# A change to a kernel

A Trainium2 kernel in raw Bass. Each change is traced through the code before it is run; then its result is given, and at the end why.

## The inputs

From the reference program:

~~~python
kernel_name = 'mk_adj_preln_d1_adj_256_b18c82'
_drawn_inputs = setup_inputs
def setup_inputs(seed: int = 0):
    np.random.seed(seed)
    _w = jnp.asarray
    def _rec_inputs():
        import jax
        import jax.numpy as jnp
        _gk = jax.random.key(seed)
        x = -0.000929 + 1 * jax.random.normal(jax.random.fold_in(_gk, 1), (8192, 256), jnp.float32)
        _w = (1.0 + jnp.arange(8192, dtype=jnp.float32)) ** -0.5
        _w = _w / _w.mean()
        _pij = jnp.clip(0.00195312 * _w[:, None] * _w[None, :], 0.0, 1.0)
        _a = jax.random.uniform(jax.random.fold_in(_gk, 2), (8192, 8192)) < _pij
        _a = jnp.logical_or(_a, jnp.eye(8192, dtype=bool))
        _af = _a.astype(jnp.float32)
        _af = _af * jax.random.uniform(jax.random.fold_in(_gk, 3), (8192, 8192), jnp.float32, 0.05, 1)
        adj = _af
        return x, adj
    x, adj = _rec_inputs()
    def _L0_gnn_setup():
        import jax, jax.numpy as jnp
        import numpy as np
        N = 4096
        IN = 256
        H = 8
        D = 32
        ALPHA = 0.2
        key = jax.random.key(seed)
        ks = jax.random.split(key, 9)
        xav = lambda k, sh: jax.random.normal(k, sh, jnp.float32) * np.float32(np.sqrt(2.0 / (sh[0] + sh[-1])))
        return {'x': jax.random.normal(ks[0], (N, IN), jnp.float32), 'adj_matrix': jax.random.uniform(ks[1], (N, N), jnp.float32), 'W': xav(ks[2], (H * D, IN)), 'We': xav(ks[3], (H, 1)), 'be': jnp.zeros((H,), jnp.float32), 'a_src': xav(ks[4], (H, D)), 'a_dst': xav(ks[5], (H, D)), 'Wr': xav(ks[6], (H * D, IN)), 'br': jnp.zeros((H * D,), jnp.float32)}
    _L0_gnn_all = _L0_gnn_setup()
    _L0_gnn_in = {k: v for k, v in _L0_gnn_all.items() if k in ('W', 'We', 'be', 'a_src', 'a_dst', 'Wr', 'br', )}
    del _L0_gnn_all
    return {
        "x": x,
        "adj": adj,
        "L0_gnn_W": _L0_gnn_in["W"],
        "L0_gnn_We": _L0_gnn_in["We"],
        "L0_gnn_be": _L0_gnn_in["be"],
        "L0_gnn_a_src": _L0_gnn_in["a_src"],
        "L0_gnn_a_dst": _L0_gnn_in["a_dst"],
        "L0_gnn_Wr": _L0_gnn_in["Wr"],
        "L0_gnn_br": _L0_gnn_in["br"],
    }
def setup_inputs(seed=0):
    import zlib
    import numpy as np
    out = dict(_drawn_inputs(seed))
    spreads = {'L0_gnn_be': (0.0, 2.0), 'L0_gnn_br': (0.0, 0.1)}
    factors = {'L0_gnn_We': 2.95, 'L0_gnn_a_src': 2.996}
    for name, (base, spread) in spreads.items():
        noise = np.random.default_rng([zlib.crc32(name.encode()), seed]).standard_normal(out[name].shape)
        drawn = base * np.exp(spread * noise) if base else spread * noise
        out[name] = jnp.asarray(drawn.astype(out[name].dtype))
    for name, factor in factors.items():
        out[name] = (out[name] * factor).astype(out[name].dtype)
    return out
~~~

## The kernel

This version passes the check below. Parts that the changes do not touch are left out, as marked.

~~~python
from contextlib import ExitStack
import numpy as np
import concourse.bass as bass
from concourse import mybir
ALU = mybir.AluOpType
ACT = mybir.ActivationFunctionType
F32 = mybir.dt.float32
U32 = mybir.dt.uint32
I32 = mybir.dt.int32
AX_X = mybir.AxisListType.X
P = 128
N = 8192
IN = 256
H = 8
D = 32
HD = H * D
TILES = N // P
UNITS = TILES // 2
ROW = HD + H
ALPHA = 0.2
EPS = 1e-5
NEG = -1e30
# ... lines 23 to 33 stand in the diff
        bounds.append(max(bounds[-1] + 8, int(round(N * (s / n) ** 2))))
    return bounds
def gat_kernel(nc, x, adj, W, We, be, a_src, a_dst, Wr, br, out):
    table = nc.dram_tensor("table", (N + PAD, ROW), F32, kind="Internal").ap()
# ... lines 38 to 43 stand in the diff
            return ctx.enter_context(nc.semaphore(name))
        banks = ctx.enter_context(nc.psum_tensor("banks", [P, 8, 512], F32))
        ps_hnT = banks[:, 0:2, :].rearrange("p u (b n) -> p u b n", b=2)
        ps_hd = banks[:, 2:6, 0:ROW + H].rearrange("p (u b) n -> p u b n", u=2)
        ps_dst = banks[:, 2:6, 384:512].rearrange("p (u b) n -> p u b n", u=2)
        ps_res = banks[:, 6:8, :].rearrange("p u (b n) -> p u b n", b=2)
# ... lines 50 to 56 stand in the diff
        w_all = sb("w_all", [P, 2, 528])
        eps = sb("eps", [P, 1])
# ... lines 59 to 86 stand in the diff
        rsum = sb("rsum", [P, H])
        rinv = sb("rinv", [P, H])
        res_sb = sb("res_sb", [P, 2, HD])
        out_sb = sb("out_sb", [P, 2, HD])
        gflat = gath[:, :, :].rearrange("p k r -> p (k r)")
        at = [0]
# ... lines 93 to 108 left out
        assert at[0] <= GSLOTS * ROW
        bias_m = gflat[:, 0:N]
        dst_bc = gflat[:, N:2 * N]
# ... lines 112 to 141 stand in the diff
        @block.sync
        def _(sp):
            sp.dma_start(w_sb, W.rearrange("(q p) n -> p q n", p=P)).then_inc(S["w_in"], 16)
            sp.dma_start(wr_sb, Wr.rearrange("(q p) n -> p q n", p=P)).then_inc(S["w_in"], 16)
            sp.dma_start(brow[:, :], br.rearrange("(a n) -> a n", a=1)).then_inc(S["small_in"], 16)
            sp.dma_start(be_all[:, :], be.partition_broadcast(P)).then_inc(S["small_in"], 16)
            sp.dma_start(we_all[:, :], We.rearrange("h a -> (h a)").partition_broadcast(P)).then_inc(S["small_in"], 16)
            sp.wait_ge(S["blk_zero"], 1)
            for q in range(2):
                for r in range(4):
                    h = 4 * q + r
                    for o, a in ((0, a_dst), (H, a_src)):
                        sp.dma_start(a_blk[D * r:D * r + D, q, o + h:o + h + 1],
                                     a[h, :].rearrange("(d a) -> d a", a=1)).then_inc(S["blk_in"], 16)
            with sp.Fori(0, UNITS // 4) as i:
                for q in range(4):
# ... lines 158 to 187 stand in the diff
                    sp.dma_start(dres[:, :], resid[bass.ts(t, P), :]).then_inc(S["d_res"], 16)
                    with sp.Fori(0, H // 2) as hp:
                        for b in range(2):
                            g = n * H + hp * 2 + b
# ... lines 192 to 202 stand in the diff
            pool.memset(eps[:, :], EPS).then_inc(S["eps_set"], 1)
            pool.memset(a_blk, 0.0).then_inc(S["blk_zero"], 1)
            pool.memset(flags[:, :], 1.0).then_inc(S["flag_init"], 1)
            for n, base in seg_base.items():
                bounds = segments(n)
                for s in range(n):
                    last = pool.memset(base[:, 8 * s:8 * s + 8], float(bounds[s] + PAD))
            last.then_inc(S["base_set"], 1)
            pool.wait_ge(S["ones_set"], 1)
            pool.affine_select(out=ident[:, :], in_=ones[:, :], compare_op=ALU.is_equal, fill=0.0,
                               base=0, pattern=[[-1, P]], channel_multiplier=1).then_inc(S["ident_set"], 1)
            with pool.Fori(0, UNITS // 2) as i:
                for q in range(2):
                    u = 2 * i + q
                    pool.wait_ge(S["hd_copied"], u + 1)
                    pool.dma_start(by_unit(table[PAD:, :], u), hd_sb[:, q, :, 0:ROW]).then_inc(S[f"hd_out{q}"], 16)
# ... lines 219 to 225 left out
                    pool.wait_ge(S[f"{q}{b}"], 16 * (UNITS // 2))
            pool.memset(gflat, 0.0).then_inc(S["gath_zero"], 1)
# ... lines 228 to 262 stand in the diff
            for c in range(2):
                dve.wait_ge(S["wt_done"], c + 1)
                v.tensor_copy(w_all[:, c, 0:HD], ps_w[:, 0:HD])
                v.tensor_copy(w_all[:, c, 272:528], ps_w[:, HD:2 * HD])
                v.tensor_copy(w_all[:, c, HD:HD + 16], ps_w2[:, 0:16]).then_inc(S["wt_copied"], 1)
            dve.sem_inc(S["x_free"], 4)
            dve.wait_ge(S["small_in"], 48)
            def normalize(u, q):
                i = u // 4 if isinstance(u, int) else u >> 2
                dve.wait_ge(S[f"x_in{q}"], 16 * i + 16)
                for b in range(2):
                    last = v.bn_stats(stat[:, q, b, :], x_sb[:, q, b, :])
                last.then_inc(S["bn_done"], 1)
                hold(dve, S["bn_done"], u + 1)
                for b in range(2):
                    last = v.bn_aggr(mv[:, q, b, :], stat[:, q, b, :])
# ... lines 279 to 284 left out
                for b in range(2):
                    last = v.tensor_scalar(hn[:, q % 2, b, :], x_sb[:, q, b, :], mv[:, q, b, 0:1],
                                           rstd[:, q, b:b + 1], ALU.subtract, ALU.mult)
                last.then_inc(S["hn_done"], 1)
            def add_biases(u, q):
# ... lines 290 to 299 left out
                dve.sem_inc(S["x_free"], 1)
# ... lines 301 to 308 left out
            for u in range(UNITS - 2, UNITS):
                add_biases(u, u % 4)
# ... lines 311 to 342 stand in the diff
                vb = val8[:, 0:VN].bitcast(U32)
                v.scalar_tensor_tensor(out=key_lo[:, 0:VN], in0=vb, scalar=LOW, in1=idx8[:, 0:VN],
# ... lines 345 to 410 stand in the diff
                                ).then_inc(S["z_ready"], 1)
                dve.wait_ge(S["exped"], c + 1)
                v.tensor_reduce(rsum[:, :], prob[:, 0:K * H].rearrange("p (k h) -> p h k", h=H), AX_X, ALU.add
                                ).then_inc(S["summed_p"], 1)
                dve.wait_ge(S["summed_p"], c + 1)
                v.reciprocal(rinv[:, :], rsum[:, :]).then_inc(S["recip"], 1)
                dve.wait_ge(S["recip"], c + 1)
                prv = prob[:, 0:K * H].rearrange("p (k h) -> p k h", h=H)
# ... lines 419 to 454 stand in the diff
                    hold(dve, S["d_mask"], n + 1)
                    def finish(g, h, b):
# ... lines 457 to 463 stand in the diff
                    def scores(g, h, b):
                        dve.wait_ge(S["d_dst"], g * 16 + 16)
                        dve.wait_ge(S["d_pv"], g + 1)
                        v.scalar_tensor_tensor(out=u_sb[b], in0=a_t, scalar=we_all[:, bass.ds(h, 1)], in1=dst_bc,
                                               op0=ALU.mult, op1=ALU.add).then_inc(S["d_u1"], 1)
                        hold(dve, S["d_u1"], g + 2)
                        v.tensor_tensor_reduce(u_sb[b], u_sb[b], bias_m, 1.0, -3e38, ALU.add, ALU.max,
                                               umax[:, b:b + 1]).then_inc(S["d_u2"], 1)
                        dve.wait_ge(S["d_u2"], g + 1)
                        v.tensor_tensor(ushift[:, b:b + 1], umax[:, b:b + 1],
                                        s_all[:, bass.ds(t, 1), bass.ds(h, 1)].rearrange("p a h -> p (a h)"),
                                        ALU.add).then_inc(S["d_m1"], 1)
                        dve.wait_ge(S["d_m1"], g + 1)
# ... lines 477 to 499 left out
                    leak(G + 7, 7, 1)
# ... lines 501 to 506 stand in the diff
            act.wait_ge(S["eps_set"], 1)
# ... lines 508 to 513 left out
            def copies(u, q):
                act.wait_ge(S["proj_done"], u + 1)
                if not isinstance(u, int) or u >= 2:
                    half = u // 2 if isinstance(u, int) else u >> 1
                    act.wait_ge(S[f"hd_out{q % 2}"], half * 16)
# ... lines 519 to 539 left out
            for b in range(2):
# ... lines 541 to 583 stand in the diff
                        s.activation(u_sb[b], u_sb[b], ACT.Identity,
                                     bias=s_all[:, bass.ds(t, 1), bass.ds(h, 1)].rearrange("p a h -> p (a h)")
                                     ).then_inc(S["d_src"], 1)
                    def head(g, h, b, last):
                        act.wait_ge(S["d_leak"], g + 1)
                        s.activation(u_sb[b], u_sb[b], ACT.Exp, bias=nmax[:, b:b + 1],
                                     accum_out=uden[:, b:b + 1]).then_inc(S["d_exp"], 1)
                        for q in range(16):
                            if q == 10 and not last:
                                add_source(g + 1, h + 1, 1 - b)
# ... lines 594 to 599 stand in the diff
                        for b in range(2):
                            head(G + hp * 2 + b, hp * 2 + b, b, False)
# ... lines 602 to 604 left out
                    act.dma_start(out[bass.ts(t, P), :], dout[:, :]).then_inc(S["d_out"], 16)
# ... lines 606 to 611 stand in the diff
            pe.wait_ge(S["ident_set"], 1)
            pe.wait_ge(S["w_in"], 32)
            pe.wait_ge(S["blk_in"], 16 * 16)
            for c in range(2):
# ... lines 616 to 620 left out
                for q in range(2):
                    last = m.matmul(ps_w2[:, 0:16], w_sb[:, q, c * P:(c + 1) * P], a_blk[:, q, :],
# ... lines 623 to 626 left out
            def turn(u, q):
                pe.wait_ge(S["hn_done"], u + 1)
                for b in range(2):
                    for c in range(2):
                        last = m.transpose(ps_hnT[:, q % 2, b, c * P:(c + 1) * P],
                                           hn[:, q % 2, b, c * P:(c + 1) * P], ident[:, :])
                last.then_inc(S["hnT_ps"], 1)
            def maps(u, q):
# ... lines 635 to 639 left out
                for b in range(2):
# ... lines 641 to 649 left out
                    last = m.matmul(ps_res[:, q, b, :], ones[0:1, :], brow[:, :], start=False, stop=True)
                last.then_inc(S["proj_done"], 1)
# ... lines 652 to 655 left out
            with pe.Fori(1, UNITS // 4) as i:
                for q in range(4):
# ... lines 658 to 676 stand in the diff
            m.matmul(ps_flag_row[0:1, 0:TILES], flagT[:, :], ident[0:TILES, 0:TILES], start=True, stop=True
                     ).then_inc(S["fl_row"], 1)
            pe.sem_inc(S["d_pv"], 2)
# ... lines 680 to 701 stand in the diff
                                for r in range(4):
                                    last = m.transpose(ps_pt[:, q % 2, r * P:(r + 1) * P],
                                                       u_sb[b][:, (4 * q + r) * P:(4 * q + r + 1) * P], ident[:, :])
                                last.then_inc(S["d_tr"], 1)
                                if q:
                                    weighted(q - 1)
# ... lines 708 to 714 stand in the diff
    import numpy as _np
# ... lines 716 to 720 left out
    for name in _INS:
        a = _np.ascontiguousarray(inputs[name])
        arrays[f"in_{name}_dram"] = a
        args.append(nc.dram_tensor(f"in_{name}_dram", a.shape, _mybir.dt.from_np(a.dtype), kind="ExternalInput").ap())
    for i, (shape, dtype) in enumerate(_OUTS):
        dt = _mybir.dt.from_np(_np.dtype(dtype))
        args.append(nc.dram_tensor(f"out_{i}_dram", shape, dt, kind="ExternalOutput").ap())
# ... lines 728 to 731 left out
~~~

## The check

Each version is built for the chip and then run in the instruction-level simulator with its race detector on. The run must end, and the outputs must be finite and agree with the reference within bounds. A version can fail by a data race, a semaphore race, a deadlock, NaN or inf, wrong values, a read of memory that it has not written, or a refusal by the build. The simulator fills memory that was never written with NaN and refuses most reads of bytes that still belong to an earlier tile. The race detector takes semaphore waits and drains, with what follows from them, as order. Queue order serves between TensorE's matmuls and transposes, except in the row-tile case below; on another engine it does not order a compute instruction's write after an earlier compute instruction's read, whatever the distance. It also counts as data races, when nothing orders them, two engines on one PSUM bank and 32-partition quadrant, reads included; two matmuls from different row tiles of one tiling mode into one bank and quadrant; and two Pool instructions in which different Q7 cores both read or both write the same 16 partitions, the cores being counted from each operand's start partition. A wait on an engine's compute instruction covers its earlier compute instructions. Most reads of SBUF or PSUM bytes last written under another tensor's name are refused, padding included.

## Change 1, to the kernel above

~~~diff
--- before.py
+++ after.py
@@ -23,11 +23,34 @@
 PAD = 64
 JBITS = 17
 LOW = (1 << JBITS) - 1
-GSLOTS = 96
-FIRST = 2
-PHASES = [(2, 4, 64, 48), (4, 8, 56, 48), (8, 16, 40, 24), (16, 32, 32, 16), (32, 64, 24, 16)]
-KMAX = max(p[2] for p in PHASES)
+GSLOTS = 94
+FIRST = 1
+PHASES = [(1, 2, 75, 96), (2, 3, 63, 48), (3, 4, 60, 48), (4, 5, 52, 48), (5, 6, 46, 48), (6, 7, 44, 48),
+          (7, 8, 42, 48), (8, 16, 38, 24), (16, 24, 31, 16), (24, 32, 28, 16), (32, 56, 23, 16), (56, 64, 21, 16)]
+KMAX = 8 * (max(p[2] for p in PHASES) // 8 + 1)
 VMAX = 8 * max(p[3] for p in PHASES)
+ACT_SLOTS = 8
+GROUP = 8
+class Phase:
+    def __init__(self, spec, landed):
+        self.t0, self.t1, self.K, self.segs = spec
+        self.n = self.t1 - self.t0
+        self.c0 = self.t0 - FIRST
+        self.rounds = self.K // 8 + 1
+        self.single = self.K > GSLOTS // 2
+        self.landed = landed
+        self.loop = self.n > 1
+    def slot0(self, b):
+        return 0 if self.single else b * (GSLOTS // 2)
+def plan():
+    landed, phases = [0, 0], []
+    for spec in PHASES:
+        ph = Phase(spec, list(landed))
+        assert ph.n == 1 or ph.n % 2 == 0
+        for c in range(ph.c0, ph.c0 + ph.n):
+            landed[c % 2] += 16 * ph.K
+        phases.append(ph)
+    return phases
 def segments(n):
     bounds = [0]
     for s in range(1, n + 1):
@@ -38,6 +61,7 @@
     resid = nc.dram_tensor("resid", (N, HD), F32, kind="Internal").ap()
     dst_rows = nc.dram_tensor("dst_rows", (H, N), F32, kind="Internal").ap()
     with ExitStack() as ctx:
+        phases = plan()
         def sb(name, shape, dt=F32):
             return ctx.enter_context(nc.sbuf_tensor(name, shape, dt))
         def sem(name):
@@ -50,7 +74,8 @@
         ps_w, ps_w2 = banks[:, 6, :], banks[:, 7, :]
         ps_sum = banks[:, 0:2, 0:HD]
         ps_pt = banks[:, 2:4, :]
-        ps_out = banks[:, 4:6, 0:D]
+        ps_acc = banks[0:D, 4:6, 0:P]
+        ps_out = banks[:, 4:6, 256:256 + D]
         ps_flag, ps_flag_row = banks[:, 6, :], banks[:, 7, :]
         ident = sb("ident", [P, P])
         ones = sb("ones", [P, P])
@@ -59,28 +84,24 @@
         brow = sb("brow", [1, HD])
         be_all = sb("be_all", [P, H])
         we_all = sb("we_all", [P, H])
-        seg_base = {n: sb(f"seg_base{n}", [P, n * 8]) for n in sorted({p[3] for p in PHASES})}
+        seg_base = {n: sb(f"seg_base{n}", [P, n * 8]) for n in sorted({ph.segs for ph in phases})}
         s_all = sb("s_all", [P, TILES, H])
         flags = sb("flags", [P, TILES])
         flagT = sb("flagT", [TILES, 1])
         flag_row = sb("flag_row", [1, TILES], I32)
+        group_row = sb("group_row", [1, TILES // GROUP], I32)
         adj_sb = sb("adj_sb", [P, 2, N])
         gath = sb("gath", [P, GSLOTS, ROW])
-        val8 = sb("val8", [P, VMAX])
-        idx8 = sb("idx8", [P, VMAX], U32)
-        jpad = sb("jpad", [P, VMAX], U32)
-        key_lo = sb("key_lo", [P, VMAX], U32)
-        key_hi = sb("key_hi", [P, VMAX], U32)
-        slot_lo = sb("slot_lo", [P, KMAX], U32)
-        slot_hi = sb("slot_hi", [P, KMAX], U32)
-        jcol = sb("jcol", [P, KMAX], U32)
-        far = sb("far", [P, KMAX])
+        work = sb("work", [P, 5 * VMAX + 4 * KMAX])
+        val8, idx8, jpad, key_lo, key_hi = (work[:, i * VMAX:(i + 1) * VMAX] for i in range(5))
+        idx8, jpad, key_lo, key_hi = (w.bitcast(U32) for w in (idx8, jpad, key_lo, key_hi))
+        slot_lo, slot_hi, jcol, far = (work[:, 5 * VMAX + i * KMAX:5 * VMAX + (i + 1) * KMAX] for i in range(4))
+        slot_lo, slot_hi, jcol = (w.bitcast(U32) for w in (slot_lo, slot_hi, jcol))
         offs = sb("offs", [P, 2, KMAX], U32)
-        aval = sb("aval", [P, KMAX], U32)
+        aval = sb("aval", [P, 2, KMAX], U32)
         ahi = sb("ahi", [P, KMAX], U32)
-        off_mask = sb("off_mask", [P, KMAX])
+        off_mask = sb("off_mask", [P, 2, KMAX])
         pre = sb("pre", [P, 2, KMAX * H])
-        z = sb("z", [P, KMAX * H])
         prob = sb("prob", [P, KMAX * H])
         flag8 = sb("flag8", [P, 1])
         rmax = sb("rmax", [P, H])
@@ -112,30 +133,43 @@
         u_sb = [adj_sb[:, 1, :], gflat[:, 2 * N:3 * N]]
         a_t = adj_sb[:, 0, :]
         pt_sb = pre[:, :, 0:512]
-        h_sb = sb("h_sb", [P, TILES * D])
+        ot_sb = sb("ot_sb", [D, 2, P])
+        h_sb = [work[:, 0:TILES * D], work[:, TILES * D:2 * TILES * D]]
         umax = sb("umax", [P, 2])
         ushift = sb("ushift", [P, 2])
         uleak = sb("uleak", [P, 2])
         nmax = sb("nmax", [P, 2])
         uden = sb("uden", [P, 2])
         urec = sb("urec", [P, 2])
-        dres = sb("dres", [P, HD])
-        dout = sb("dout", [P, HD])
+        dres = prob[:, 0:HD]
+        dout = prob[:, HD:2 * HD]
         S = {n: sem(n) for n in (
             "ones_set", "held", "ident_set", "blk_zero", "blk_in", "w_in", "small_in", "wt_done", "wt_copied",
             "x_in0", "x_in1", "x_in2", "x_in3", "x_free", "bn_done", "mv_done", "sd_done", "eps_set", "rstd_done", "hn_done", "hnT_ps", "hnT_done",
             "proj_done", "hd_copied", "dst_copied", "s_done", "res_done",
             "hd_out0", "hd_out1", "res_out0", "res_out1", "dst_out0", "dst_out1", "gath_zero", "pad_out", "base_set",
             "adj_in0", "adj_in1", "maxed", "scanned", "jadd", "jshift", "keyed", "masked_keys", "sorted_",
-            "dec1", "dec2", "dec3", "decoded", "az1", "az2", "pre_done", "offs_ready", "flag_a", "flag_b",
+            "dec1", "dec2", "decoded", "az1", "az2", "pre_done", "flag_a", "flag_b",
             "gath_in0", "gath_in1", "z1", "z2", "z3", "z_ready", "exped", "summed_p", "recip", "normed",
             "weighted", "tile_sum", "out_copied", "out_st0", "out_st1", "res_in0", "res_in1",
-            "fl_t", "fl_max", "fl_row", "fl_ready", "flag_init",
-            "d_adj", "d_free", "d_mask", "d_dst", "d_h", "d_u1", "d_u2", "d_m1", "d_m2", "d_m", "d_leak", "d_src", "d_exp",
+            "fl_t", "fl_max", "fl_row", "fl_ready", "gr_ready", "act_weighted", "flag_init",
+            "d_adj", "d_free", "d_mask", "d_dst", "d_h0", "d_h1", "d_acc", "d_ot", "d_oT", "d_u1", "d_u2", "d_m1", "d_m2", "d_m", "d_leak", "d_src", "d_exp",
             "d_tr", "d_ev", "d_used", "d_pv", "d_rec", "d_fin", "d_res", "d_out")}
         def hold(eng, semaphore, value):
             eng.wait_ge(semaphore, value)
             eng.sem_inc(S["held"], 1)
+        def flagged_tiles(eng, body):
+            with eng.Fori(0, TILES // GROUP) as gr:
+                some = eng.value_load(group_row[0:1, bass.ds(gr, 1)], min_val=0, max_val=1)
+                with eng.If(some > 0):
+                    with eng.Fori(0, GROUP) as r:
+                        t = gr * GROUP + r
+                        flag = eng.value_load(flag_row[0:1, bass.ds(t, 1)], min_val=0, max_val=1)
+                        with eng.If(flag > 0):
+                            body(eng, t)
+        def dve_parts(K):
+            n = K - ACT_SLOTS
+            return [(0, (n + 1) // 2), ((n + 1) // 2, n)]
         load_adj = lambda t: adj[bass.ts(t, P), :]
         by_unit = lambda a, u: a[bass.ts(u, 2 * P), :].rearrange("(b p) n -> p b n", p=P)
         block = ctx.enter_context(nc.Block())
@@ -158,30 +192,25 @@
                     u = 4 * i + q
                     sp.wait_ge(S["x_free"], u + 1)
                     sp.dma_start(x_sb[:, q, :, :], by_unit(x, u)).then_inc(S[f"x_in{q}"], 16)
-            c = 0
-            for t0, t1, K, NS in PHASES:
-                def load(t, c, b):
+            for ph in phases:
+                def load(j):
+                    t, c = j + ph.t0, j + ph.c0
+                    b = (ph.c0 + (j if isinstance(j, int) else parity)) % 2
+                    if not isinstance(c, int) or c >= 2:
+                        sp.wait_ge(S["scanned"], c - 1)
                     sp.dma_start(adj_sb[:, b, :], load_adj(t)).then_inc(S[f"adj_in{b}"], 16)
-                if t0 == FIRST:
-                    for t in range(t0, t1):
-                        if c >= 2:
-                            sp.wait_ge(S["scanned"], c - 1)
-                        load(t, c, t % 2)
-                        c += 1
+                if not ph.loop:
+                    load(0)
                 else:
-                    with sp.Fori(0, (t1 - t0) // 2) as i:
-                        for b in range(2):
-                            sp.wait_ge(S["scanned"], 2 * i + (c + b - 1))
-                            load(2 * i + (t0 + b), c, b)
-                    c += t1 - t0
+                    with sp.Fori(0, ph.n // 2) as i:
+                        for parity in range(2):
+                            load(2 * i + parity)
             sp.sem_inc(S["d_free"], 1)
             sp.sem_inc(S["d_u1"], 1)
             done = sp.alloc_register("dense_sp")
             sp.reg_mov(done, 0)
-            sp.wait_ge(S["fl_ready"], 1)
-            with sp.Fori(0, TILES) as t:
-                flag = sp.value_load(flag_row[0:1, bass.ds(t, 1)], min_val=0, max_val=1)
-                with sp.If(flag > 0):
+            sp.wait_ge(S["gr_ready"], 1)
+            def dense_tile(sp, t):
                     n = sp.snap(done)
                     sp.wait_ge(S["d_free"], n + 1)
                     sp.dma_start(a_t, load_adj(t)).then_inc(S["d_adj"], 16)
@@ -192,11 +221,12 @@
                             h = hp * 2 + b
                             sp.wait_ge(S["d_u1"], g + 1)
                             sp.dma_start(dst_bc, dst_rows[bass.ds(h, 1), :].partition_broadcast(P)[:, 0, :]).then_inc(S["d_dst"], 16)
-                            sp.wait_ge(S["d_pv"], g + 2)
-                            sp.dma_start(h_sb[:, :].rearrange("p (c d) -> p c d", d=D),
+                            sp.wait_ge(S["d_pv"], g + 1)
+                            sp.dma_start(h_sb[b][:, :].rearrange("p (c d) -> p c d", d=D),
                                          table[PAD:, :].rearrange("(c p) r -> p c r", p=P)[:, :, bass.ts(h, D)]
-                                         ).then_inc(S["d_h"], 16)
+                                         ).then_inc(S[f"d_h{b}"], 16)
                     sp.reg_add(done, done, 1)
+            flagged_tiles(sp, dense_tile)
         @block.gpsimd
         def _(pool):
             pool.memset(ones[:, :], 1.0).then_inc(S["ones_set"], 1)
@@ -228,35 +258,37 @@
             pool.wait_ge(S["gath_zero"], 1)
             pool.dma_start(table[0:PAD, :], gath[0:PAD, 0, :]).then_inc(S["pad_out"], 16)
             pool.wait_ge(S["pad_out"], 16)
-            c = 0
-            single = False
-            for t0, t1, K, NS in PHASES:
-                if single and K <= GSLOTS // 2:
-                    pool.wait_ge(S["tile_sum"], c)
-                single = K > GSLOTS // 2
-                def gather(i):
-                    for b in range(2):
-                        if not isinstance(i, int) or c + b:
-                            pool.wait_ge(S["tile_sum"], 2 * i + (c + b - (0 if single else 1)))
-                        hold(pool, S["offs_ready"], 2 * i + (c + b + 1))
-                        g0 = 0 if single else b * (GSLOTS // 2)
-                        for k in range(K):
-                            pool.indirect_dma_start(
-                                gath[:, g0 + k, :], None, table[:, :],
-                                bass.IndirectOffsetOnAxis(ap=offs[:, b, k:k + 1], axis=0),
-                                bounds_check=N + PAD - 1, oob_is_err=False).then_inc(S[f"gath_in{b}"], 16)
-                if t1 - t0 == 2:
-                    gather(0)
+            def gather(ph, j, b, after_single):
+                c, t, K = j + ph.c0, j + ph.t0, ph.K
+                pool.wait_ge(S["decoded"], c + 1)
+                pv = pre[:, b, 0:K * H].rearrange("p (k h) -> p k h", h=H)
+                g = nc.gpsimd
+                g.tensor_tensor(pv, aval[:, b, 0:K].bitcast(F32).unsqueeze(2).to_broadcast([P, K, H]),
+                                we_all[:, :].unsqueeze(1).to_broadcast([P, K, H]), ALU.mult).then_inc(S["az1"], 1)
+                pool.wait_ge(S["az1"], c + 1)
+                g.tensor_tensor(pv, pv, s_all[:, bass.ds(t, 1), :].to_broadcast([P, K, H]), ALU.add
+                                ).then_inc(S["az2"], 1)
+                pool.wait_ge(S["az2"], c + 1)
+                g.tensor_tensor(pv, pv, off_mask[:, b, 0:K].unsqueeze(2).to_broadcast([P, K, H]), ALU.add
+                                ).then_inc(S["pre_done"], 1)
+                behind = 0 if ph.single or after_single else 1
+                if not isinstance(c, int) or c - behind > 0:
+                    hold(pool, S["tile_sum"], c - behind)
+                for k in range(K):
+                    pool.indirect_dma_start(
+                        gath[:, ph.slot0(b) + k, :], None, table[:, :],
+                        bass.IndirectOffsetOnAxis(ap=offs[:, b, k:k + 1], axis=0),
+                        bounds_check=N + PAD - 1, oob_is_err=False).then_inc(S[f"gath_in{b}"], 16)
+            was_single = [False, False]
+            for ph in phases:
+                if not ph.loop:
+                    gather(ph, 0, ph.c0 % 2, was_single[1])
                 else:
-                    with pool.Fori(0, (t1 - t0) // 2) as i:
-                        gather(i)
-                c += t1 - t0
-        def gather_counts():
-            base, at = [], 0
-            for t0, t1, K, NS in PHASES:
-                base.append(at)
-                at += (t1 - t0) // 2 * 16 * K
-            return base
+                    assert not any(was_single) and not ph.single
+                    with pool.Fori(0, ph.n // 2) as i:
+                        for q in range(2):
+                            gather(ph, 2 * i + q, (ph.c0 + q) % 2, False)
+                was_single = [was_single[1], ph.single]
         @block.vector
         def _(dve):
             v = nc.vector
@@ -311,32 +343,35 @@
             dve.wait_ge(S["base_set"], 1)
             dve.wait_ge(S["flag_init"], 1)
             dve.wait_ge(S["s_done"], UNITS)
-            bases = gather_counts()
-            rounds_before = []
-            r = 0
-            for t0, t1, K, NS in PHASES:
-                rounds_before.append(r)
-                r += (t1 - t0) * (2 * (K // 8))
-            def scan(ph, j, b):
-                t0, t1, K, NS = PHASES[ph]
-                c = j + (t0 - FIRST)
-                VN = 8 * NS
-                bounds = segments(NS)
-                hold(dve, S[f"adj_in{b}"], (c // 2 if isinstance(c, int) else c >> 1) * 16 + 16)
+            sorted_before, r = [], 0
+            for ph in phases:
+                sorted_before.append(r)
+                r += ph.n * 2 * ph.rounds
+            def halved(c):
+                return c // 2 if isinstance(c, int) else c >> 1
+            def scan(p, j, b):
+                ph = phases[p]
+                c, t, K, R = j + ph.c0, j + ph.t0, ph.K, ph.rounds
+                VN = 8 * ph.segs
+                bounds = segments(ph.segs)
+                hold(dve, S[f"adj_in{b}"], halved(c) * 16 + 16)
                 a = adj_sb[:, b, :]
-                for s in range(NS):
+                for s in range(ph.segs):
                     last = v.max(val8[:, 8 * s:8 * s + 8], a[:, bounds[s]:bounds[s + 1]])
                 last.then_inc(S["maxed"], 1)
                 hold(dve, S["maxed"], c + 1)
-                for s in range(NS):
+                for s in range(ph.segs):
                     last = v.max_index(idx8[:, 8 * s:8 * s + 8], val8[:, 8 * s:8 * s + 8],
                                        a[:, bounds[s]:bounds[s + 1]])
                 last.then_inc(S["scanned"], 1)
                 v.tensor_reduce(flag8[:, :], val8[:, 0:VN].rearrange("p (s e) -> p s e", e=8)[:, :, 7],
                                 AX_X, ALU.max).then_inc(S["flag_a"], 1)
                 dve.wait_ge(S["scanned"], c + 1)
-                v.tensor_tensor(jpad[:, 0:VN], idx8[:, 0:VN], seg_base[NS][:, :], ALU.add).then_inc(S["jadd"], 1)
+                v.tensor_tensor(jpad[:, 0:VN], idx8[:, 0:VN], seg_base[ph.segs][:, :], ALU.add).then_inc(S["jadd"], 1)
                 dve.wait_ge(S["jadd"], c + 1)
+                v.scalar_tensor_tensor(out=jpad[:, 0:VN], in0=val8[:, 0:VN], scalar=0.0, in1=jpad[:, 0:VN],
+                                       op0=ALU.is_gt, op1=ALU.mult).then_inc(S["masked_keys"], 1)
+                dve.wait_ge(S["masked_keys"], c + 1)
                 v.tensor_scalar(idx8[:, 0:VN], jpad[:, 0:VN], JBITS, None, ALU.logical_shift_left
                                 ).then_inc(S["jshift"], 1)
                 dve.wait_ge(S["jshift"], c + 1)
@@ -345,66 +380,51 @@
                                        op0=ALU.bitwise_and, op1=ALU.bitwise_or)
                 v.scalar_tensor_tensor(out=key_hi[:, 0:VN], in0=vb, scalar=JBITS, in1=idx8[:, 0:VN],
                                        op0=ALU.logical_shift_right, op1=ALU.bitwise_or).then_inc(S["keyed"], 1)
-                dve.wait_ge(S["keyed"], c + 1)
+                hold(dve, S["keyed"], c + 1)
                 kl, kh = key_lo[:, 0:VN].bitcast(F32), key_hi[:, 0:VN].bitcast(F32)
-                for k in (kl, kh):
-                    last = v.scalar_tensor_tensor(out=k, in0=val8[:, 0:VN], scalar=0.0, in1=k,
-                                                  op0=ALU.is_gt, op1=ALU.mult)
-                last.then_inc(S["masked_keys"], 1)
-                hold(dve, S["masked_keys"], c + 1)
-                sl, sh = slot_lo[:, 0:K].bitcast(F32), slot_hi[:, 0:K].bitcast(F32)
-                R = K // 8
+                sl, sh = slot_lo[:, 0:8 * R].bitcast(F32), slot_hi[:, 0:8 * R].bitcast(F32)
                 for q in range(R):
                     s8 = slice(8 * q, 8 * q + 8)
                     v.max(sl[:, s8], kl)
                     v.max(sh[:, s8], kh).then_inc(S["sorted_"], 1)
-                    hold(dve, S["sorted_"], j * (2 * R) + (rounds_before[ph] + 2 * q + 1))
+                    hold(dve, S["sorted_"], j * (2 * R) + (sorted_before[p] + 2 * q + 1))
                     if q < R - 1:
                         v.match_replace(kl, sl[:, s8], kl, 0.0)
                         v.match_replace(kh, sh[:, s8], kh, 0.0).then_inc(S["sorted_"], 1)
                     else:
                         v.tensor_scalar(jcol[:, 0:K], slot_lo[:, 0:K], JBITS, None, ALU.logical_shift_right
                                         ).then_inc(S["sorted_"], 1)
-                    hold(dve, S["sorted_"], j * (2 * R) + (rounds_before[ph] + 2 * q + 2))
+                    hold(dve, S["sorted_"], j * (2 * R) + (sorted_before[p] + 2 * q + 2))
                 v.tensor_scalar(far[:, 0:K], jcol[:, 0:K], 1.0, float(2 * N), ALU.is_lt, ALU.mult)
-                v.tensor_scalar(off_mask[:, 0:K], jcol[:, 0:K], 1.0, NEG, ALU.is_lt, ALU.mult).then_inc(S["dec1"], 1)
-                dve.wait_ge(S["dec1"], c + 1)
-                if ph > 0 or not isinstance(j, int) or j >= 2:
-                    pass
-                v.tensor_tensor(offs[:, b, 0:K], jcol[:, 0:K], far[:, 0:K], ALU.add).then_inc(S["offs_ready"], 1)
+                v.tensor_scalar(off_mask[:, b, 0:K], jcol[:, 0:K], 1.0, NEG, ALU.is_lt, ALU.mult
+                                ).then_inc(S["dec1"], 1)
                 v.tensor_scalar(ahi[:, 0:K], slot_hi[:, 0:K], JBITS, 0x7FFFFFFF, ALU.logical_shift_left,
                                 ALU.bitwise_and).then_inc(S["dec2"], 1)
+                dve.wait_ge(S["dec1"], c + 1)
+                v.tensor_tensor(offs[:, b, 0:K], jcol[:, 0:K], far[:, 0:K], ALU.add)
                 dve.wait_ge(S["dec2"], c + 1)
-                v.scalar_tensor_tensor(out=aval[:, 0:K], in0=slot_lo[:, 0:K], scalar=LOW, in1=ahi[:, 0:K],
-                                       op0=ALU.bitwise_and, op1=ALU.bitwise_or).then_inc(S["dec3"], 1)
+                v.scalar_tensor_tensor(out=aval[:, b, 0:K], in0=slot_lo[:, 0:K], scalar=LOW, in1=ahi[:, 0:K],
+                                       op0=ALU.bitwise_and, op1=ALU.bitwise_or).then_inc(S["decoded"], 1)
                 dve.wait_ge(S["flag_a"], c + 1)
-                t = j + t0
-                v.tensor_tensor(flags[:, bass.ds(t, 1)], flag8[:, :], sl[:, K - 1:K], ALU.max
+                v.tensor_tensor(flags[:, bass.ds(t, 1)], flag8[:, :], sl[:, K:K + 1], ALU.max
                                 ).then_inc(S["flag_b"], 1)
-                dve.wait_ge(S["dec3"], c + 1)
-                pv = pre[:, b, 0:K * H].rearrange("p (k h) -> p k h", h=H)
-                v.tensor_tensor(pv, aval[:, 0:K].bitcast(F32).unsqueeze(2).to_broadcast([P, K, H]),
-                                we_all[:, :].unsqueeze(1).to_broadcast([P, K, H]), ALU.mult).then_inc(S["az1"], 1)
-                dve.wait_ge(S["az1"], c + 1)
-                v.tensor_tensor(pv, pv, s_all[:, bass.ds(t, 1), :].to_broadcast([P, K, H]), ALU.add).then_inc(S["az2"], 1)
-                dve.wait_ge(S["az2"], c + 1)
-                v.tensor_tensor(pv, pv, off_mask[:, 0:K].unsqueeze(2).to_broadcast([P, K, H]), ALU.add
-                                ).then_inc(S["pre_done"], 1)
-            def edges(ph, j, b):
-                t0, t1, K, NS = PHASES[ph]
-                c = j + (t0 - FIRST)
-                g0 = 0 if K > GSLOTS // 2 else b * (GSLOTS // 2)
-                half = j // 2 if isinstance(j, int) else j >> 1
-                dve.wait_ge(S[f"gath_in{b}"], half * (16 * K) + (bases[ph] + 16 * K))
+            def edges(p, j, b):
+                ph = phases[p]
+                c, K, g0 = j + ph.c0, ph.K, ph.slot0(b)
+                if isinstance(j, int):
+                    turn = (j - (b - ph.c0) % 2) // 2
+                else:
+                    turn = j >> 1
+                dve.wait_ge(S[f"gath_in{b}"], turn * (16 * K) + (ph.landed[b] + 16 * K))
                 dve.wait_ge(S["pre_done"], c + 1)
-                zv = z[:, 0:K * H].rearrange("p (k h) -> p k h", h=H)
-                v.tensor_tensor(zv, pre[:, b, 0:K * H].rearrange("p (k h) -> p k h", h=H),
-                                gath[:, g0:g0 + K, HD:ROW], ALU.add).then_inc(S["z1"], 1)
+                z = pre[:, b, 0:K * H]
+                zv = z.rearrange("p (k h) -> p k h", h=H)
+                v.tensor_tensor(zv, zv, gath[:, g0:g0 + K, HD:ROW], ALU.add).then_inc(S["z1"], 1)
                 dve.wait_ge(S["z1"], c + 1)
-                v.scalar_tensor_tensor(out=z[:, 0:K * H], in0=z[:, 0:K * H], scalar=ALPHA, in1=z[:, 0:K * H],
+                v.scalar_tensor_tensor(out=z, in0=z, scalar=ALPHA, in1=z,
                                        op0=ALU.mult, op1=ALU.max).then_inc(S["z2"], 1)
                 dve.wait_ge(S["z2"], c + 1)
-                zh = z[:, 0:K * H].rearrange("p (k h) -> p h k", h=H)
+                zh = z.rearrange("p (k h) -> p h k", h=H)
                 v.tensor_reduce(rmax[:, :], zh, AX_X, ALU.max).then_inc(S["z3"], 1)
                 dve.wait_ge(S["z3"], c + 1)
                 v.tensor_tensor(zv, zv, rmax[:, :].unsqueeze(1).to_broadcast([P, K, H]), ALU.subtract
@@ -419,36 +439,35 @@
                 v.tensor_tensor(prv, prv, rinv[:, :].unsqueeze(1).to_broadcast([P, K, H]), ALU.mult
                                 ).then_inc(S["normed"], 1)
                 dve.wait_ge(S["normed"], c + 1)
-                for q in range(2):
-                    ks = K // 2
-                    gv = gath[:, g0 + q * ks:g0 + (q + 1) * ks, 0:HD].rearrange("p k (h d) -> p k h d", d=D)
-                    pb = prob[:, q * ks * H:(q + 1) * ks * H].rearrange("p (k h) -> p k h", h=H)
-                    v.tensor_tensor(gv, gv, pb.unsqueeze(3).to_broadcast([P, ks, H, D]), ALU.mult
+                for lo, hi in dve_parts(K):
+                    gv = gath[:, g0 + lo:g0 + hi, 0:HD].rearrange("p k (h d) -> p k h d", d=D)
+                    pb = prob[:, lo * H:hi * H].rearrange("p (k h) -> p k h", h=H)
+                    v.tensor_tensor(gv, gv, pb.unsqueeze(3).to_broadcast([P, hi - lo, H, D]), ALU.mult
                                     ).then_inc(S["weighted"], 1)
+            par = lambda ph, q: (ph.c0 + q) % 2
             scan(0, 0, 0)
-            for ph, (t0, t1, K, NS) in enumerate(PHASES):
-                n = t1 - t0
-                if n > 2:
-                    with dve.Fori(0, n // 2 - 1) as i:
-                        scan(ph, 2 * i + 1, 1)
-                        edges(ph, 2 * i, 0)
-                        scan(ph, 2 * i + 2, 0)
-                        edges(ph, 2 * i + 1, 1)
-                scan(ph, n - 1, 1)
-                edges(ph, n - 2, 0)
-                if ph + 1 < len(PHASES):
-                    scan(ph + 1, 0, 0)
-                edges(ph, n - 1, 1)
+            for p, ph in enumerate(phases):
+                if ph.loop:
+                    with dve.Fori(0, ph.n // 2 - 1) as i:
+                        for q in range(2):
+                            scan(p, 2 * i + (q + 1), par(ph, q + 1))
+                            edges(p, 2 * i + q, par(ph, q))
+                    scan(p, ph.n - 1, par(ph, 1))
+                    edges(p, ph.n - 2, par(ph, 0))
+                if p + 1 < len(phases):
+                    scan(p + 1, 0, par(phases[p + 1], 0))
+                edges(p, ph.n - 1, par(ph, ph.n - 1))
             dve.wait_ge(S["fl_t"], 1)
             v.tensor_reduce(flagT[:, :], ps_flag[0:TILES, 0:P], AX_X, ALU.max).then_inc(S["fl_max"], 1)
             dve.wait_ge(S["fl_row"], 1)
             v.tensor_scalar(flag_row[:, :], ps_flag_row[0:1, 0:TILES], 0.0, None, ALU.is_gt).then_inc(S["fl_ready"], 1)
+            dve.wait_ge(S["fl_ready"], 1)
+            v.tensor_reduce(group_row[:, :], flag_row[:, :].rearrange("p (g r) -> p g r", r=GROUP), AX_X, ALU.max
+                            ).then_inc(S["gr_ready"], 1)
             done = dve.alloc_register("dense_dve")
             dve.reg_mov(done, 0)
-            dve.wait_ge(S["fl_ready"], 1)
-            with dve.Fori(0, TILES) as t:
-                flag = dve.value_load(flag_row[0:1, bass.ds(t, 1)], min_val=0, max_val=1)
-                with dve.If(flag > 0):
+            dve.wait_ge(S["gr_ready"], 1)
+            def dense_tile(dve, t):
                     n = dve.snap(done)
                     dve.wait_ge(S["d_adj"], n * 16 + 16)
                     v.tensor_scalar(bias_m, a_t, 0.0, NEG, ALU.is_le, ALU.mult).then_inc(S["d_mask"], 1)
@@ -457,7 +476,7 @@
                         dve.wait_ge(S["d_exp"], g + 1)
                         v.reciprocal(urec[:, b:b + 1], uden[:, b:b + 1]).then_inc(S["d_rec"], 1)
                         dve.wait_ge(S["d_rec"], g + 1)
-                        dve.wait_ge(S["d_pv"], g + 3)
+                        dve.wait_ge(S["d_oT"], g + 1)
                         v.scalar_tensor_tensor(out=dout[:, bass.ts(h, D)], in0=ps_out[:, b, :],
                                                scalar=urec[:, b:b + 1], in1=dres[:, bass.ts(h, D)],
                                                op0=ALU.mult, op1=ALU.add).then_inc(S["d_fin"], 1)
@@ -501,6 +520,7 @@
                     finish(G + 6, 6, 0)
                     finish(G + 7, 7, 1)
                     dve.reg_add(done, done, 1)
+            flagged_tiles(dve, dense_tile)
         @block.scalar
         def _(act):
             s = nc.scalar
@@ -541,43 +561,51 @@
                 act.wait_ge(S[f"res_out{b}"], 16 * (UNITS // 2))
             def load_res(t, b):
                 act.dma_start(res_sb[:, b, :], resid[bass.ts(t, P), :]).then_inc(S[f"res_in{b}"], 16)
-            def tile(ph, j, b, i):
-                t0, t1, K, NS = PHASES[ph]
-                c = j + (t0 - FIRST)
-                t = j + t0
-                c2 = i + (t0 - FIRST) // 2
+            def exps(p, j, b):
+                ph = phases[p]
+                c, K = j + ph.c0, ph.K
                 act.wait_ge(S["z_ready"], c + 1)
-                s.activation(prob[:, 0:K * H], z[:, 0:K * H], ACT.Exp).then_inc(S["exped"], 1)
+                s.activation(prob[:, 0:K * H], pre[:, b, 0:K * H], ACT.Exp).then_inc(S["exped"], 1)
+                act.wait_ge(S["normed"], c + 1)
+                for k in range(K - ACT_SLOTS, K):
+                    for h in range(H):
+                        g = gath[:, ph.slot0(b) + k, h * D:(h + 1) * D]
+                        last = s.activation(g, g, ACT.Copy, scale=prob[:, k * H + h:k * H + h + 1])
+                last.then_inc(S["act_weighted"], 1)
+            def store(p, j, b):
+                ph = phases[p]
+                c, t = j + ph.c0, j + ph.t0
                 act.wait_ge(S["tile_sum"], c + 1)
-                if not isinstance(c2, int) or c2:
-                    act.wait_ge(S[f"out_st{b}"], c2 * 16)
+                if not isinstance(c, int):
+                    act.wait_ge(S[f"out_st{b}"], (c >> 1) * 16)
+                elif c >= 2:
+                    act.wait_ge(S[f"out_st{b}"], c // 2 * 16)
                 s.activation(out_sb[:, b, :], ps_sum[:, b, :], ACT.Copy).then_inc(S["out_copied"], 1)
-                load_res(t + 2, b) if not (isinstance(t, int) and t + 2 >= TILES) else None
+                if not isinstance(t, int) or t + 2 < TILES:
+                    load_res(t + 2, b)
                 act.wait_ge(S["out_copied"], c + 1)
                 act.dma_start(out[bass.ts(t, P), :], out_sb[:, b, :]).then_inc(S[f"out_st{b}"], 16)
             load_res(FIRST, 0)
             load_res(FIRST + 1, 1)
-            for ph, (t0, t1, K, NS) in enumerate(PHASES):
-                pairs = (t1 - t0) // 2
-                body = pairs - 1 if t1 == TILES else pairs
-                if body == 1:
-                    tile(ph, 0, 0, 0)
-                    tile(ph, 1, 1, 0)
-                else:
-                    with act.Fori(0, body) as i:
-                        for b in range(2):
-                            tile(ph, 2 * i + b, b, i)
-                if t1 == TILES:
-                    for b in range(2):
-                        tile(ph, 2 * (pairs - 1) + b, b, pairs - 1)
+            par = lambda ph, q: (ph.c0 + q) % 2
+            exps(0, 0, 0)
+            for p, ph in enumerate(phases):
+                if ph.loop:
+                    with act.Fori(0, ph.n // 2 - 1) as i:
+                        for q in range(2):
+                            exps(p, 2 * i + (q + 1), par(ph, q + 1))
+                            store(p, 2 * i + q, par(ph, q))
+                    exps(p, ph.n - 1, par(ph, 1))
+                    store(p, ph.n - 2, par(ph, 0))
+                if p + 1 < len(phases):
+                    exps(p + 1, 0, par(phases[p + 1], 0))
+                store(p, ph.n - 1, par(ph, ph.n - 1))
             for b in range(2):
-                act.wait_ge(S[f"out_st{b}"], 16 * ((TILES - FIRST) // 2))
+                act.wait_ge(S[f"out_st{b}"], 16 * ((TILES - FIRST + 1 - b) // 2))
             done = act.alloc_register("dense_act")
             act.reg_mov(done, 0)
-            act.wait_ge(S["fl_ready"], 1)
-            with act.Fori(0, TILES) as t:
-                flag = act.value_load(flag_row[0:1, bass.ds(t, 1)], min_val=0, max_val=1)
-                with act.If(flag > 0):
+            act.wait_ge(S["gr_ready"], 1)
+            def dense_tile(act, t):
                     n = act.snap(done)
                     def add_source(g, h, b):
                         act.wait_ge(S["d_m"], g + 1)
@@ -594,6 +622,8 @@
                             act.wait_ge(S["d_tr"], g * 16 + (q + 1))
                             act.wait_ge(S["d_used"], g * 16 + (q + 1))
                             s.activation(pt_sb[:, q % 2, :], ps_pt[:, q % 2, :], ACT.Copy).then_inc(S["d_ev"], 1)
+                        act.wait_ge(S["d_acc"], g + 1)
+                        s.activation(ot_sb[:, b, :], ps_acc[:, b, :], ACT.Copy).then_inc(S["d_ot"], 1)
                     G = n * H
                     add_source(G, 0, 0)
                     with act.Fori(0, H // 2 - 1) as hp:
@@ -606,6 +636,7 @@
                     act.wait_ge(S["d_out"], n * 16 + 16)
                     act.sem_inc(S["d_free"], 1)
                     act.reg_add(done, done, 1)
+            flagged_tiles(act, dense_tile)
         @block.tensor
         def _(pe):
             m = nc.tensor
@@ -658,19 +689,26 @@
                     turn(4 * i + q, q)
                     maps(4 * i + (q - 1), (q - 1) % 4)
             maps(UNITS - 1, 3)
-            for ph, (t0, t1, K, NS) in enumerate(PHASES):
-                with pe.Fori(0, (t1 - t0) // 2) as i:
-                    for b in range(2):
-                        c = 2 * i + (b + t0 - FIRST)
-                        g0 = 0 if K > GSLOTS // 2 else b * (GSLOTS // 2)
-                        pe.wait_ge(S[f"res_in{b}"], i * 16 + 16 * ((t0 - FIRST) // 2 + 1))
-                        m.matmul(ps_sum[:, b, :], ident[:, :], res_sb[:, b, :], start=True, stop=False)
-                        for k in range(K):
-                            if k % (K // 2) == 0:
-                                pe.wait_ge(S["weighted"], c * 2 + (k // (K // 2) + 1))
-                            last = m.matmul(ps_sum[:, b, :], ident[:, :], gath[:, g0 + k, 0:HD],
-                                            start=False, stop=(k == K - 1))
-                        last.then_inc(S["tile_sum"], 1)
+            def tile_sums(ph, j, b):
+                c, K, g0 = j + ph.c0, ph.K, ph.slot0(b)
+                pe.wait_ge(S[f"res_in{b}"], (c // 2 if isinstance(c, int) else c >> 1) * 16 + 16)
+                m.matmul(ps_sum[:, b, :], ident[:, :], res_sb[:, b, :], start=True, stop=False)
+                for n, (lo, hi) in enumerate(dve_parts(K)):
+                    pe.wait_ge(S["weighted"], c * 2 + (n + 1))
+                    for k in range(lo, hi):
+                        m.matmul(ps_sum[:, b, :], ident[:, :], gath[:, g0 + k, 0:HD], start=False, stop=False)
+                pe.wait_ge(S["act_weighted"], c + 1)
+                for k in range(K - ACT_SLOTS, K):
+                    last = m.matmul(ps_sum[:, b, :], ident[:, :], gath[:, g0 + k, 0:HD],
+                                    start=False, stop=(k == K - 1))
+                last.then_inc(S["tile_sum"], 1)
+            for ph in phases:
+                if not ph.loop:
+                    tile_sums(ph, 0, ph.c0 % 2)
+                else:
+                    with pe.Fori(0, ph.n // 2) as i:
+                        for q in range(2):
+                            tile_sums(ph, 2 * i + q, (ph.c0 + q) % 2)
             pe.wait_ge(S["flag_b"], TILES - FIRST)
             m.transpose(ps_flag[0:TILES, 0:P], flags[:, :], ident[:, :]).then_inc(S["fl_t"], 1)
             pe.wait_ge(S["fl_max"], 1)
@@ -680,22 +718,20 @@
             pe.sem_inc(S["d_used"], 2)
             done = pe.alloc_register("dense_pe")
             pe.reg_mov(done, 0)
-            pe.wait_ge(S["fl_ready"], 1)
-            with pe.Fori(0, TILES) as t:
-                flag = pe.value_load(flag_row[0:1, bass.ds(t, 1)], min_val=0, max_val=1)
-                with pe.If(flag > 0):
+            pe.wait_ge(S["gr_ready"], 1)
+            def dense_tile(pe, t):
                     n = pe.snap(done)
                     with pe.Fori(0, H // 2) as hp:
                         for b in range(2):
                             g = n * H + hp * 2 + b
                             pe.wait_ge(S["d_exp"], g + 1)
-                            pe.wait_ge(S["d_h"], g * 16 + 16)
-                            hv = h_sb[:, :].rearrange("p (c d) -> p c d", d=D)
+                            pe.wait_ge(S[f"d_h{b}"], n * (16 * H // 2) + (hp * 16 + 16))
+                            hv = h_sb[b][:, :].rearrange("p (c d) -> p c d", d=D)
                             def weighted(q):
                                 pe.wait_ge(S["d_ev"], g * 16 + (q + 1))
                                 for r in range(4):
-                                    last = m.matmul(ps_out[:, b, :], pt_sb[:, q % 2, r * P:(r + 1) * P],
-                                                    hv[:, 4 * q + r, :], start=(q == 0 and r == 0),
+                                    last = m.matmul(ps_acc[:, b, :], hv[:, 4 * q + r, :],
+                                                    pt_sb[:, q % 2, r * P:(r + 1) * P], start=(q == 0 and r == 0),
                                                     stop=(q == 15 and r == 3))
                                 return last.then_inc(S["d_used"], 1)
                             for q in range(16):
@@ -708,7 +744,11 @@
                             weighted(15)
                             pe.wait_ge(S["d_used"], (g + 1) * 16 + 2)
                             pe.sem_inc(S["d_pv"], 1)
+                            pe.sem_inc(S["d_acc"], 1)
+                            pe.wait_ge(S["d_ot"], g + 1)
+                            m.transpose(ps_out[:, b, :], ot_sb[:, b, :], ident[0:D, 0:D]).then_inc(S["d_oT"], 1)
                     pe.reg_add(done, done, 1)
+            flagged_tiles(pe, dense_tile)
 _INS = ["x", "adj", "L0_gnn_W", "L0_gnn_We", "L0_gnn_be", "L0_gnn_a_src", "L0_gnn_a_dst", "L0_gnn_Wr", "L0_gnn_br"]
 _OUTS = [((N, HD), "float32")]
 def kernel(**inputs):
~~~

### Trace

1. Hunks in order.
- Constants: GSLOTS 94, FIRST 1, twelve phases. KMAX = 8*(75//8+1) = 80, VMAX = 768. New `Phase`, `plan`.
- PSUM: `ps_acc = banks[0:D, 4:6, 0:P]`, `ps_out` moved to columns 256:288 of banks 4, 5.
- SBUF: `work` (5*768+4*80 = 4160 words) holds the scan buffers and later `h_sb[0..1]`. `aval` and `off_mask` are doubled, `z` is folded into `pre`, `dres` and `dout` alias `prob`. New `ot_sb`, `group_row`.
- Semaphores added: decoded in use, act_weighted, gr_ready, d_h0/1, d_acc, d_ot, d_oT.
- SP: adj loads per phase, dense h load waits `d_pv >= g+1`.
- Pool: the three `pre` operations move into `gather`.
- DVE: masking moves to `jpad`, rounds K//8+1, `dve_parts`, group flags, `finish` waits on d_oT.
- ACT: `exps` weights the last 8 slots, `store` is split off, dense copy to `ot_sb`.
- PE: `tile_sums`, swapped dense matmul, extra transpose.

2. Space per partition, in bytes. adj_sb 65536, gath 94*264*4 = 99264, work 16640, seg_base (96+48+24+16)*32 = 5888, pre 5120, prob 2560, w_all 4224, s_all 2048, res_sb+out_sb 4096, ident+ones 1024, brow 1024, ot_sb 1024, offs+aval+off_mask 1920, ahi 320, flags+flag_row 512, small ones about 250. The sum is about 211450, against about 212,800 if 16 KiB are reserved. It fits by roughly 1.4 KB. `gflat[:, 2*N:3*N]` needs 24576 ≤ 24816. The `at[0]` carve (lines 93 to 108) is left out. `h_sb` needs 4096 ≤ 4160, `dout` 512 ≤ 640, `pt_sb` 512 ≤ 640.

3. Phase table. c = t−1. Single (K > 47): c = 0..3. c = 4, 5, 6 have K 46, 44, 42. Loops start at c0 = 7, 15, 23, 31, 55, all odd. `after_single` holds for c = 1..4. At the first loop `was_single` is [False, False], so the assert holds. Slots 47+46 = 93 ≤ 94.

4. `landed`. Parity 0 gets c0 (75), c2 (60) and so on. In a loop, `turn = j >> 1`, b = par(q): c=7, b=1, waits landed[1]+16*38. For j = n−2 = 6, b = 1, `(b - c0) % 2` = 0, turn 3. For j = 7, b = 0, (0−7)%2 = 1, turn 3. These match four tiles per parity. Final `out_st`: b=0 has 32 tiles, b=1 has 31, as c = 0..62 requires.

5. Does the gather overwrite a slot still in use? Gather c waits `tile_sum >= c - behind`. With behind 1, tile c−2 has been summed, and it had the same half. c=4 (slots 0:46) waits for tile 3 summed. c=5 (47:91) waits tile_sum ≥ 4, so single tile 3 is summed too. c=0 has no wait and follows `pad_out` on Pool. Two tiles on one `gath_in{b}` cannot be in flight together, since c−2 is summed first.

6. Pool write of `pre[:, b]` in gather c follows only `decoded >= c+1`. Earlier users of `pre[:, b]` on other engines are DVE edges(c−2) and ACT Exp(c−2). DVE order is scan(c−1), edges(c−2), scan(c). edges(c−2) holds `dve.wait_ge(S["exped"], c + 1)`, and scan(c) increments decoded later on the same engine. The wait on decoded covers both users.

7. DVE write of `aval[b]`, `off_mask[b]`, `offs[b]` in scan(c) against Pool reads of tile c−2. edges(c−2) waits `pre_done >= c-1` and the full `gath_in{b}` count before scan(c), which closes all three. `offs` has no increment of its own, but the decoded instruction comes after it.

8. Same-engine order inside scan. jpad is rewritten in place after the jadd wait. The idx8 write follows masked_keys. The next scan's `val8` write follows reads ordered by keyed, and the flag_a wait precedes it. The flags instruction reads `sl[:, K:K+1]` and `flag8` and increments flag_b, which DVE does not wait on. Between it and scan(c+1) lies edges(c−1) with waits z1.., on later DVE instructions, which cover it. For scan(0) then scan(1) no edges lies between, but the flag8 write of scan(1) follows `hold(maxed)` on a later instruction, and sl is written after keyed. The `aval` instruction reads `slot_lo` and `ahi`, rewritten only after those waits. K < 8R always (75 < 80, 63 < 64, 31 < 32, 23 < 24), so `sl[:, K]` is written.

9. `prob` between tiles. ACT Exp(c+1) writes `prob` after z_ready(c+1), a DVE instruction later than the weighting reads of tile c. For most tiles it also overwrites words that ACT's own copies of tile c read as `scale=prob[...]`. ACT order: exps(0), exps(1), store(0), exps(2), store(1). Between the copies of exps(0) and Exp(1) the only wait is `z_ready >= 2`. Does it follow from act_weighted(0)? z_ready(1) needs gath_in1 of tile 1, which needs `tile_sum >= 1` (behind 0), which needs `act_weighted >= 1`. Closed for c = 0..3, as gathers 1..4 have behind 0.

10. The same question at c=4→5. ACT order: exps(4), store(3), exps(5). store(3) waits tile_sum ≥ 4 (act_weighted of tile 3) and `out_copied >= 4` on the Copy into `out_sb`. That Copy is an ACT instruction issued after the copies of exps(4), so the wait covers them. Every later tile has a store between exps calls. Closed.

11. Deadlock? store(c) waits tile_sum c+1 after exps(c+1), which needs gather c+1, which needs at most tile_sum c+1. tile_sum(c) needs weighted(c), act_weighted(c), `res_in{b}` of tile c, loaded in store(c−2), earlier than exps(c). DVE scan(c+1) needs nothing from the gathers. No cycle.

12. `ps_sum[:, b]` reuse: PE's start matmul of tile c waits on res_in. `load_res(t + 2, b)` is issued after the Copy that reads ps_sum without a wait between; these lines keep their former order. `res_sb[b]` is free by tile_sum. By the stated rule the DMA's completion may not cover the Copy; the pattern is unchanged, a residual doubt only.

13. Dense path. Tile 0 keeps flag 1.0, so it runs. d_pv starts at 2. The `h_sb[b]` load for g waits `d_pv >= g+1`, which means heads up to g−2 finished only if the count reaches g+1: 2 + finished ≥ g+1 gives finished ≥ g−1 heads, 0..g−2. Head g−2 is the last reader of `h_sb[b]`. Closed. The wait n*64 + hp*16+16 matches four loads per tile.

14. Bank 4+b, quadrant 0. PE accumulates `ps_acc`, ACT copies after d_acc, PE transposes after d_ot, DVE reads `ps_out[:, b]` in finish(g) after d_oT. Head g+2's matmuls write the same bank: is finish(g) before them? They wait d_ev and d_exp(g+2), which follows d_leak(g+2) from DVE. The order of finish(g) against leak(g+2) is in lines 477 to 499, left out. The printed tail is `leak(G + 7, 7, 1)`, then `finish(G + 6...)`, which fits finish(g) after leak(g+1) and before leak(g+2). The transpose of g+2 is likewise later. finish(g) needs d_oT(g), from head(g) on ACT, which needs add_source(g+1) and d_m(g+1), earlier than leak(g+1).

15. Row tiles. The new transpose has 32 input partitions; the `ps_acc` matmuls use 128 rows, a different tiling mode, and waits d_used and d_ot separate them. `ot_sb[b]` rewrite for g+2 follows d_acc(g+2), a sequencer increment after d_used, covering the transpose of g.

16. Aliases. `dres` and `h_sb` are written after gr_ready, which follows all tile sums through fl_t and DVE's later instructions. They carry the names `prob` and `work` throughout. Values: masked jpad gives jcol 0 and off_mask NEG; overflow beyond K sets the flag through `sl[:, K]`. Unfetched slots hold finite data times probability 0.

17. No printed line gives a certain fault. The riskiest new access is Exp(c+1) over `prob` after ACT's own scale reads, closed by `act.wait_ge(S["out_copied"], c + 1)`. Remaining risks are a bank race in the unseen DVE order and tight space. A pass is forecast.

Verdict before the run: it passes the check (chance of passing: 62 in 100).

### Result

The version failed with a data race.

~~~text
PsumBankConflict: PSUM bank conflict (core 0): PE WRITE(banks) and the earlier Activation READ(banks) both use PSUM bank 0, partitions 0-31, and nothing orders them: the earlier instruction is Activation instruction #261 and engine PE is only synchronized with Activation instructions through #260.
Prior Instruction I-7776 : ACT Activation wait:S[tile_sum]>=1 out=[dt.float32@out_sb_set:[[512, 128], [1, 256]]] in=[dt.float32@banks_set:[[4096, 128], [1, 256]], 0, 1, 0] func=ActivationFunctionType.Copy  update:S[out_copied]++1
Current Instruction I-10705 :  PE Matmult wait:S[res_in0]>=32 out=[dt.float32@banks_set:[[4096, 128], [1, 256]]] in=[dt.float32@res_sb_set:[[512, 128], [1, 256]], dt.float32@ident_set:[[128, 128], [1, 128]]] start_tensor_calc=True stop_tensor_calc=False tile_size=(128, 128) tile_position=(0, 0) 
~~~

## Trying a fix

PE's opening matmul of c=2, which waits `res_in0>=32`, writes bank 0 while ACT's Copy for c=0, which waits `tile_sum>=1`, may still read it. PE is synchronized with Activation only through #260; the Copy is #261. In `store`, `load_res(t + 2, b)` is issued before the `out_copied` wait, so its completion does not cover the Copy. Step 12 saw this gap but let it pass as unchanged. Formerly ACT waited for `out_copied` of tile c before the Exp of c+1, and `weighted` of c+1 carried that order to PE. The change runs `exps(c+1)` before `store(c)`, cutting that path. The reload has to follow the Copy's completion. Moving the existing wait above it serves both banks in every phase and adds no semaphore.

~~~diff
--- before.py
+++ after.py
@@ -582,7 +582,7 @@
                     act.wait_ge(S[f"out_st{b}"], c // 2 * 16)
                 s.activation(out_sb[:, b, :], ps_sum[:, b, :], ACT.Copy).then_inc(S["out_copied"], 1)
+                act.wait_ge(S["out_copied"], c + 1)
                 if not isinstance(t, int) or t + 2 < TILES:
                     load_res(t + 2, b)
-                act.wait_ge(S["out_copied"], c + 1)
                 act.dma_start(out[bass.ts(t, P), :], out_sb[:, b, :]).then_inc(S[f"out_st{b}"], 16)
             load_res(FIRST, 0)
~~~

Every tile from c=2 on has its residual loaded by `store(c-2)`, so its `res_in` wait now carries the completed Copy of the same bank to PE. The moved wait needs only the Copy just issued, so it adds no cycle, and counts and space stay the same. The remaining risk is a second fault that the first hid, in later phases or in the dense path, whose left-out lines settle some of the orders. Chance of passing: 77 in 100.

The patched version passed the check.

The run confirms that the moved `out_copied` wait closes the reported race and that nothing behind it fails the check; the patched version was not run on a chip. The patch cures the fault. It gives up the overlap of the residual load's issue with the Copy, and keeps `exps(c+1)` ahead of `store(c)`. A wait on `out_copied` in `tile_sums`, before the `start=True` matmul, would be another place.

## Why change 1 failed

The check's rule decides: two engines on one PSUM bank and quadrant need an order, reads included, and a wait on an engine's compute instruction covers that instruction and the engine's earlier compute instructions, not later ones. Before the change the Copy stood ahead of the next Exp, whose `exped` led through `weighted` to PE.

The Trainium skill ("PSUM — Partial Sum Buffer") states that such an overlap raises `PSUM_COLLISION` with wrong reads. Harm is possible on a chip, though the DMA would have to land before the Copy ends (not run).

The trace in hindsight. Step 12 asked the right question, named the pair, and closed it wrongly: "these lines keep their former order" and "the pattern is unchanged, a residual doubt only". It assumed that unchanged lines keep their protection, without asking what had ordered them. The ACT order written out in step 9, "exps(0), exps(1), store(0)", puts Copy(0) after every ACT compute instruction that PE waits on before tile 2; only the residual DMA is issued later, and in the failing version its completion does not cover the Copy. Listing those waits (`res_in0 >= 32`, `weighted` and `act_weighted` of tile 1) would have given a race present on every schedule under the check's rule, so step 17, "No printed line gives a certain fault", is false.

The total of about 211450 bytes in step 2 recounts.

To carry over. When a change reorders the work on an engine that evacuates a PSUM bank, list again the waits that precede the next matmul into that bank and find one that rests, directly or through other engines, on the evacuating instruction, a later compute instruction of that engine or a later drain of it. A DMA issued after the copy without a wait is not such an order.
